# A change to a kernel

A Trainium2 kernel in raw Bass. Each change is traced through the code before it is run; then its result is given, and at the end why.

## The inputs

From the reference program:

~~~python
kernel_name = 'mk_gnn_ffn_d1_gnn_r8_70b83b'
~~~

The reference program's inputs, by name, type and shape:

~~~text
x: float32 [6250, 256]
src: int32 [106250]
dst: int32 [106250]
L0_gnn_W1: float32 [256, 512]
L0_gnn_b1: float32 [512]
L0_gnn_W2: float32 [512, 256]
L0_gnn_b2: float32 [256]
L0_ffn_router_w: float32 [8, 256]
L0_ffn_w1: float32 [8, 682, 256]
L0_ffn_w2: float32 [8, 256, 682]
L0_ffn_w3: float32 [8, 682, 256]
~~~

## The kernel

This version passes the check below. Parts that the changes do not touch are left out, as marked.

~~~python
import concourse.bass as bass
from concourse import mybir
from contextlib import ExitStack
RMAX = bass.bass_isa.ReduceOp.max
P = 128
N, C, H, E = 6250, 256, 682, 8
GH = 512
NT = (N + P - 1) // P
ROWS = NT * P
DUMP = ROWS
ALLR = ROWS + P
EDGES = 106250
GT = 8
EG = (EDGES + P * GT - 1) // (P * GT)
ET = EG * GT
QT = 4
NCOPY = 4
TG = 7
NG = NT // TG
HB = 3
FT = (2 * ROWS + E * (P - 1)) // P
MT = FT + 3
TAB = (E - 1) * ROWS + MT * P
HC = 341
KC = 6
KH = 114
W13 = 2 * 4 * HC
W2C = KC * C
W2B = E * W13
WCOLS = W2B + E * W2C
WCH = WCOLS // EG
SY, SX, SW, SH = 64.0, 64.0, 64.0, 4.0
EPS = 1e-5
assert NT == TG * NG and WCH * EG == WCOLS and EG % 2 == 0 and FT % 2 == 1 and NG == 7
def gnn_moe(nc, x, srcT, dstT, src_rows, gw1t, gb1t, gw2, gb2, rwt, wall, out):
    f32, f16, bf16 = mybir.dt.float32, mybir.dt.float16, mybir.dt.bfloat16
    i32, u32 = mybir.dt.int32, mybir.dt.uint32
    ALU, ACT, AX = mybir.AluOpType, mybir.ActivationFunctionType, mybir.AxisListType
    ds = bass.ds
    Offset = bass.IndirectOffsetOnAxis
    dram = lambda name, shape, dt: nc.dram_tensor(name, shape, dt).ap()
# ... lines 42 to 45 left out
    table = dram("table", (TAB, 2), i32)
# ... lines 47 to 49 left out
    with ExitStack() as ctx:
        sb = lambda name, shape, dt: ctx.enter_context(nc.sbuf_tensor(name, shape, dt))
        sem = lambda name: ctx.enter_context(nc.semaphore(name))
        WH = sb("WH", [P, WCOLS], f16)
        WL = sb("WL", [P, WCOLS], f16)
# ... lines 55 to 71 left out
        ident = sb("ident", [P, P], f32)
        before = sb("before", [P, P], f16)
        ones_h = sb("ones_h", [P, P], f16)
        ones_r = sb("ones_r", [1, P], f32)
        ones_b = sb("ones_b", [3, P], bf16)
# ... lines 77 to 81 left out
        src_i = sb("src_i", [P, ET], i32)
        src_f = sb("src_f", [P, ET], f32)
        dst_i = sb("dst_i", [P, ET], i32)
        loc_f = sb("loc_f", [P, ET], f32)
# ... lines 86 to 92 left out
        w12 = sb("w12", [P, 2, C], f32)
        b12 = sb("b12", [1, C], f32)
        brows = sb("brows", [3, C], bf16)
        b1col = sb("b1col", [P, 4], f32)
        b2row = sb("b2row", [1, C], f32)
        rw_sb = sb("rw_sb", [P, 2, E], f32)
        ROOM = 11520
        room = sb("room", [P, ROOM], f32)
        cur = [0]
        def take(words, dt, pattern=None, **sizes):
            v = room[:, cur[0]:cur[0] + words]
            cur[0] += words
            assert cur[0] <= ROOM, cur[0]
            if dt != f32:
                v = v.bitcast(dt)
            return v.rearrange(pattern, **sizes) if pattern else v
# ... lines 109 to 115 left out
        isdup = take(GT, f32)
        away = take(GT, f32)
        eidx = take(2 * GT, i32, "p (s k) -> p s k", s=2)
        gidx_b = take(1, i32)
        gw_a = room[:, 2 * GT * C:2 * GT * C + 8 * C].rearrange("p (j c) -> p j c", c=C)
        bsplit = room[0:1, 0:3 * C // 2].bitcast(bf16).rearrange("p (n c) -> p n c", n=3)
        cur[0] = 0
        hsum = take(HB * TG * C, f32, "p (s t c) -> p s t c", s=HB, t=TG)
        xres = take(2 * TG * C, f32, "p (s t c) -> p s t c", s=2, t=TG)
        xhat = take(TG * C, f32, "p (t c) -> p t c", t=TG)
        xT = take(2 * C, f32, "p (s k n) -> p s k n", s=2, k=2)
        hT = loc_f[:, 0:2 * C].rearrange("p (s k n) -> p s k n", s=2, k=2)
        cur[0] = 0
        xg = take(2 * C, f32, "p (s c) -> p s c", s=2)
        xTh = take(C, f16, "p (s k n) -> p s k n", s=2, k=2)
        xTl = take(C, f16, "p (s k n) -> p s k n", s=2, k=2)
        sg = take(2 * HC, f32, "p (s n) -> p s n", s=2)
        hb = take(KC * KH, f32)
        hTh = take(KC * P // 2, f16, "p (j n) -> p j n", j=KC)
        hTl = take(KC * P // 2, f16, "p (j n) -> p j n", j=KC)
        yg = take(C, f32)
        slots = take(2 * MT, i32, "p (i w) -> p i w", w=2)
        slotsf = slots.bitcast(f32)
# ... lines 139 to 145 left out
        exs = sb("exs", [P, TG, 8], f32)
        prb = sb("prb", [P, 4, TG], f32)
        oneh_e = sb("oneh_e", [P, 2, TG, E], f32)
        picked = sb("picked", [P, TG, E], f16)
        rank = sb("rank", [P, TG, E], f32)
        prod = sb("prod", [P, 2, TG, E], f32)
        place = sb("place", [P, 2, TG], f32)
        place_i = sb("place_i", [P, 2, TG], i32)
        base = sb("base", [P, E], f32)
        tok = sb("tok", [P, TG], f32)
        load_ = sb("load_", [P, TG, 2, 2], i32)
        loadf = load_[:, :, :, :].bitcast(f32)
        cnt = sb("cnt", [P, E], f32)
        cnt_i = sb("cnt_i", [P, E], i32)
        ntl = sb("ntl", [P, E], f32)
        tend = sb("tend", [P, E], f32)
        jump = sb("jump", [P, E], f32)
        tnum_i = sb("tnum_i", [P, MT], i32)
        tnum = sb("tnum", [P, MT], f32)
        past, acc_e, acc_r = (src_f[:, k * MT:(k + 1) * MT] for k in range(3))
        meta = sb("meta", [P, 3, MT], i32)
        gidx = sb("gidx", [P, 2], i32)
        sidx = sb("sidx", [P, 1], i32)
        ps = ctx.enter_context(nc.psum_tensor("ps", [P, 8, 512], f32))
# ... lines 170 to 208 left out
        s_h3 = [sem(f"s_h3{s}") for s in range(HB)]
        s_xr = [sem(f"s_xr{s}") for s in range(2)]
        s_ht = sem("s_ht")
        s_htc = sem("s_htc")
        s_z = sem("s_z")
        s_x2 = sem("s_x2")
        s_xn = sem("s_xn")
        s_xt = sem("s_xt")
        s_xtc = sem("s_xtc")
        s_lg = sem("s_lg")
        s_mx = sem("s_mx")
        s_ex = sem("s_ex")
        s_pk = sem("s_pk")
        s_rk = sem("s_rk")
        s_pos = sem("s_pos")
        s_scat = sem("s_scat")
        s_st = [sem(f"s_st{s}") for s in range(2)]
        s_sth = sem("s_sth")
        s_meta = sem("s_meta")
        s_slot = [sem(f"s_slot{s}") for s in range(2)]
        s_cp = sem("s_cp")
        s_xg = [sem(f"s_xg{s}") for s in range(2)]
# ... lines 231 to 243 left out
        ZW = 2560
        INIT_ALL = 16 * ((NCOPY - 1) * (ALLR // P * C // ZW) + 3 + 1 + 1 + 1 + 2 * NG)
        def part(v, i, n=1):
            return v[:, i:i + n] if isinstance(i, int) else v[:, ds(i, n)]
        def apart(eng):
            eng.nop(nofuse=True)
        def later(value):
            return not isinstance(value, int) or value > 0
        def turns(eng, body, count):
            body(0)
            with eng.Fori(1, count) as turn:
                body(turn)
        class Chain:
            def __init__(self, eng, s):
                self.eng, self.s, self.n, self.turn, self.start, self.steps = eng, s, 0, 0, 0, 0
            def __call__(self, ins):
                ins.then_inc(self.s, 1)
                self.n += 1
                self.eng.wait_ge(self.s, self.turn * self.steps + self.n)
                if self.steps:
                    apart(self.eng)
            def enter(self, turn, steps):
                if not self.steps:
                    self.start = self.n
                self.turn, self.steps, self.n = turn, steps, self.start
            def leave(self, count):
                assert self.n - self.start == self.steps, self.n - self.start
                self.n, self.turn, self.steps = self.start + count * self.steps, 0, 0
        @block.sync
        def _(sp):
            sp.dma_start(src_i[:, :], srcT).then_inc(s_in, 16)
            sp.dma_start(dst_i[:, :], dstT).then_inc(s_in, 16)
            sp.dma_start(srow_i, src_rows).then_inc(s_in, 16)
            for g in range(NG):
# ... lines 278 to 282 left out
            sp.dma_start(b2row[:, :], gb2).then_inc(s_gw, 16)
            sp.dma_start(rw_sb[:, :, :], rwt.rearrange("(k p) e -> p k e", p=P)).then_inc(s_gw, 16)
            sp.wait_ge(s_zero, 1)
            for r in range(1, NCOPY):
# ... lines 287 to 292 left out
            sp.wait_ge(s_tab, 1)
            sp.dma_start(table.rearrange("(p t) w -> p t w", p=P), tab_init).then_inc(s_init, 16)
            sp.wait_ge(s_srow, 1)
            sp.dma_start(srow_d.rearrange("w (p t) -> p w t", p=P), srow_h).then_inc(s_init, 16)
# ... lines 297 to 305 left out
            def group_loads(g, s):
                win = sp.value_load(part(win_i[0:1, :], g), min_val=0, max_val=N - 1)
                sp.dma_start(srow[0:2, s, :], part(srow_d, g * GT * P, GT * P)).then_inc(s_row[s], 16)
                with sp.If(wide == 0):
                    for k in range(GT):
                        sp.dma_start(ybuf[16 * k:16 * k + 16, s, 0, :],
                                     yhl[ds(win + 16 * k, 16), :]).then_inc(s_win[s], 16)
                sp.dma_start(wstage[:, s, :], wall[g] if isinstance(g, int)
                             else wall[ds(g, 1), :, :].rearrange("a p n -> p (a n)")).then_inc(s_wst[s], 16)
            for g in range(2):
                group_loads(g, g)
            with sp.Fori(0, EG // 2 - 1) as it:
                for s in range(2):
# ... lines 319 to 323 left out
                    group_loads(g + 2, s)
            for r in range(NCOPY):
                sp.wait_ge(s_add[r], 16 * (ET // NCOPY))
            sp.wait_ge(s_wl, EG)
            def sum_load(g):
                if g >= HB:
                    sp.wait_ge(s_ht, (g - HB + 1) * TG)
                sp.dma_start(hsum[:, g % HB, :, :], agg_t[0][:, g * TG:(g + 1) * TG, :])\
                    .then_inc(s_h0[g % HB], 16)
            sum_load(0)
            for g in range(NG):
                s, t = g % 2, slice(g * TG, (g + 1) * TG)
                if g + 1 < NG:
                    sum_load(g + 1)
                if g >= 2:
                    sp.wait_ge(s_xn, (g - 1) * TG)
                    sp.wait_ge(s_st[s], g // 2 * 16)
                sp.dma_start(xres[:, s, :, :], x_t[:, t, :]).then_inc(s_xr[s], 16)
            sp.wait_ge(s_meta, 1)
            sp.wait_ge(s_scat, 16 * 2 * NT)
            for s in range(2):
                sp.wait_ge(s_st[s], 16 * ((NG + 1 - s) // 2))
            sp.wait_ge(s_sth, 16 * NG)
            def slot_loads(it):
                for s in range(2):
                    i = it * 2 + s
                    row = sp.value_load(meta[0:1, 0, ds(i, 1)], min_val=0, max_val=TAB - P)
                    if later(it * 16):
                        sp.wait_ge(s_slot[s], it * 16)
                    apart(sp)
                    sp.dma_start(slots[:, ds(i, 1), :],
                                 table[ds(row, P), :].rearrange("(a p) w -> p a w", p=P)).then_inc(s_slot[s], 16)
            turns(sp, slot_loads, MT // 2)
            for s in range(2):
                sp.wait_ge(s_slot[s], MT // 2 * 16)
        @block.gpsimd
        def _(pool):
# ... lines 361 to 386 left out
            def edge_groups(it):
                for s in range(2):
                    g = it * 2 + s
                    with pool.If(wide == 1):
                        if later(g * 4):
                            pool.wait_ge(s_ob, g * 4)
                        for k in range(GT):
                            if later((it * GT + k) * 16):
                                pool.wait_ge(s_win[s], (it * GT + k) * 16)
                            pool.tensor_copy(gidx_b, dst_i[:, ds(g * GT + k, 1)]).then_inc(s_wcp, 1)
                            pool.wait_ge(s_wcp, g * GT + k + 1)
                            apart(pool)
                            pool.indirect_dma_start(ybuf[:, s, k, :], None, yhl[:, :],
                                                    Offset(ap=gidx_b, axis=0)).then_inc(s_win[s], 16)
                        pool.wait_ge(s_win[s], (it + 1) * GT * 16)
                    pool.wait_ge(s_idx, g + 1)
                    for k in range(GT):
# ... lines 404 to 406 left out
                        if later((g * (GT // NCOPY) + k // NCOPY) * 16):
                            pool.wait_ge(s_add[r], (g * (GT // NCOPY) + k // NCOPY) * 16)
                        apart(pool)
                        pool.indirect_dma_start(agg[r][:, :], Offset(ap=eidx[:, s, k:k + 1], axis=0),
# ... lines 411 to 415 left out
            for r in range(NCOPY):
                pool.wait_ge(s_add[r], 16 * (ET // NCOPY))
            def add_copy(g, r):
                s = g % HB
                if r == 1:
                    pool.wait_ge(s_h0[s], g // HB * 16 + 16)
                else:
                    pool.wait_ge(s_h3[s], (g // HB * (NCOPY - 1) + r - 1) * 16)
                pool.dma_start(hsum[:, s, :, :], agg_t[r][:, g * TG:(g + 1) * TG, :],
                               accum_op=ALU.add).then_inc(s_h3[s], 16)
            for step in range(NCOPY + HB - 1):
                for g in range(min(step + 1, HB + 1)):
                    if 1 <= step + 1 - g < NCOPY:
                        add_copy(g, step + 1 - g)
            for g in range(NG):
                pool.wait_ge(s_pos, g + 1)
                for t in range(TG):
                    for k in range(2):
                        pool.indirect_dma_start(table[:, :], Offset(ap=place_i[:, k, t:t + 1], axis=0),
                                                load_[:, t, k, :], None).then_inc(s_scat, 16)
                    if g + HB + 1 < NG and t in (0, 2, 4):
                        add_copy(g + HB + 1, 1 + t // 2)
            def fetch(i, s, seen, done, copies):
                pool.wait_ge(s_slot[s], seen)
                if later(done):
                    pool.wait_ge(p_x, done)
                pool.tensor_copy(gidx[:, s:s + 1], slots[:, i, 0:1] if isinstance(i, int)
                                 else slots[:, ds(i, 1), 0]).then_inc(s_cp, 1)
                pool.wait_ge(s_cp, copies)
                apart(pool)
                pool.indirect_dma_start(xg[:, s, :], None, xhat_d[:, :],
                                        Offset(ap=gidx[:, s:s + 1], axis=0)).then_inc(s_xg[s], 16)
            def add_out(i, copies):
                if later(i * 16):
                    pool.wait_ge(s_acc, i * 16)
                pool.tensor_copy(sidx[:, :], slots[:, i, 0:1] if isinstance(i, int)
                                 else slots[:, ds(i, 1), 0]).then_inc(s_cp, 1)
                pool.wait_ge(s_cp, copies)
                pool.wait_ge(d_y, i + 1)
                apart(pool)
                pool.indirect_dma_start(out[:, :], Offset(ap=sidx[:, :], axis=0), yg, None,
                                        bounds_check=ALLR - 1, oob_is_err=True,
                                        compute_op=ALU.add).then_inc(s_acc, 16)
# ... lines 459 to 461 left out
            for i in range(3):
                fetch(i, i % 2, i // 2 * 16 + 16, i - 1, i + 1)
            def tiles(it):
                for o in range(2):
                    i = it * 2 + 1 + o
                    fetch(i + 2, 1 - o, it * 16 + 32 + 16 * o, i + 1, it * 4 + 2 * o + 4)
                    add_out(i - 1, it * 4 + 2 * o + 5)
# ... lines 469 to 474 left out
        def _(pe):
# ... lines 476 to 481 left out
            for j in range(4):
                mm(ps[0:1, 2, 0:C], b1col[:, j:j + 1], gw_a[:, 4 + j, :], start=j == 0, stop=False)
            mm(ps[0:1, 2, 0:C], ones_r[0:1, 0:1], b2row[:, :], start=False, stop=True).then_inc(s_w12, 1)
            pe.wait_ge(s_w12c, 1)
            pe.wait_ge(s_edges, 1)
            wide = pe.value_load(wide_i[0:1, 0:1], min_val=0, max_val=1)
            def edge_groups(it):
                for s in range(2):
# ... lines 490 to 493 left out
                    for q in range(2):
                        mm(ps[:, q, :], mix[:, :], srow[0:2, s, q * QT * P:(q + 1) * QT * P],
                           start=True, stop=True).then_inc(s_bc, 1)
                    pe.wait_ge(s_one, g + 1)
                    if later(g):
# ... lines 499 to 510 left out
                    for j in range(GT // 2):
# ... lines 512 to 515 left out
                        for k in (2 * j, 2 * j + 1):
                            rows = ybuf[:, s, 0, :] if k == 0 else ybuf[:, s, ds(wide * k, 1), :]
                            m = msel[:, k // QT, (k % QT) * P:(k % QT + 1) * P]
                            for h in range(2):
                                y = rows[:, h * C:(h + 1) * C] if k == 0 else \
                                    rows[:, :, h * C:(h + 1) * C].rearrange("p a c -> p (a c)")
                                last = mm(ps[:, 4 + j % 2, (k % 2) * C:(k % 2 + 1) * C], m, y,
                                          start=h == 0, stop=h == 1)
                        last.then_inc(s_o, 1)
            turns(pe, edge_groups, EG // 2)
            def gnn_out(g):
                pe.wait_ge(s_h3[g % HB], (g // HB + 1) * 16 * (NCOPY - 1))
                if g:
                    pe.wait_ge(s_x2, g)
                def turn_sum(t):
                    n = g * TG + t
                    if n >= 2:
                        pe.wait_ge(s_htc, n - 1)
                    for k in range(2):
                        last = nc.tensor.transpose(ps[:, n % 2, k * P:(k + 1) * P],
                                                   hsum[:, g % HB, t, k * P:(k + 1) * P], ident[:, :])
                    last.then_inc(s_ht, 1)
                turn_sum(0)
                for t in range(TG):
                    if t + 1 < TG:
                        turn_sum(t + 1)
                    n = g * TG + t
                    pe.wait_ge(s_htc, n + 1)
                    z = ps[:, 2 + t // 2, (t % 2) * C:(t % 2 + 1) * C]
                    for k in range(2):
                        mm(z, hT[:, n % 2, k, :], w12[:, k, :], start=k == 0, stop=False)
                    last = mm(z, ones_b[:, :], brows[:, :], start=False, stop=True)
                    last.then_inc(s_z, 1)
            def router(g):
                if g:
                    pe.wait_ge(s_mx, g)
                def turn_x(t):
                    n = g * TG + t
                    if n >= 2:
                        pe.wait_ge(s_xtc, n - 1)
                    pe.wait_ge(s_xn, n + 1)
                    for k in range(2):
                        last = nc.tensor.transpose(ps[:, n % 2, k * P:(k + 1) * P],
                                                   xhat[:, t, k * P:(k + 1) * P], ident[:, :])
                    last.then_inc(s_xt, 1)
                turn_x(0)
                for t in range(TG):
                    if t + 1 < TG:
                        turn_x(t + 1)
                    n = g * TG + t
                    pe.wait_ge(s_xtc, n + 1)
                    for k in range(2):
                        last = mm(ps[:, 6, t * E:(t + 1) * E], xT[:, n % 2, k, :], rw_sb[:, k, :],
                                  start=k == 0, stop=k == 1)
                    last.then_inc(s_lg, 1)
            def ranks(g):
                pe.wait_ge(s_pk, g + 1)
                if g:
                    pe.wait_ge(s_pos, g)
                flat = picked[:, :, :].rearrange("p t e -> p (t e)")
                mm(ps[:, 7, 0:TG * E], before[:, :], flat, start=True, stop=False, skip_group_check=True)
                for d in range(1, TG):
                    mm(ps[:, 7, d * E:TG * E], ones_h[:, :], flat[:, 0:(TG - d) * E], start=False,
                       stop=d == TG - 1, skip_group_check=True)
                for t in range(TG):
                    last = mm(ps[:, 7, 64:64 + E], ones_h[:, :], picked[:, t, :], start=t == 0, stop=t == TG - 1)
                last.then_inc(s_rk, 1)
            pe.wait_ge(s_bias3, 16)
            gnn_out(0)
            gnn_out(1)
            router(0)
            for g in range(NG):
                if g + 2 < NG:
                    gnn_out(g + 2)
                ranks(g)
                if g + 1 < NG:
                    router(g + 1)
            def turn_tile(i, s, seen):
                pe.wait_ge(s_xg[s], seen)
                if later(i):
                    pe.wait_ge(d_x, i)
                for k in range(2):
                    last = nc.tensor.transpose(ps[:, 6, k * P:(k + 1) * P], xg[:, s, k * P:(k + 1) * P], ident[:, :])
                last.then_inc(p_x, 1)
            def hidden(i, s, halves, col, first):
                for c in halves:
                    if not first:
                        pe.wait_ge(d_h, i * 2 - 1 + c)
                    for k, (xp, wp) in enumerate(((xTh, WH), (xTh, WL), (xTl, WH))):
                        for kk in range(2):
                            for m in range(2):
                                o = kk * 4 * HC + c * 2 * HC + m * HC
                                last = mm(ps[:, 2 * c + m, 0:HC], xp[:, s, kk, :], wp[:, ds(col + o, HC)],
                                          start=k == 0 and kk == 0, stop=k == 2 and kk == 1)
                    last.then_inc(p_h, 1)
            def turn_h(i):
                pe.wait_ge(d_h, i * 2 + 2)
                if later(i * 2):
                    pe.wait_ge(d_t, i * 2)
                for j in range(KC):
                    last = nc.tensor.transpose(ps[0:KH, 4 + j // 3, (j % 3) * P:(j % 3 + 1) * P],
                                               hb[:, j * KH:(j + 1) * KH], ident[:, :])
                    if j % 3 == 2:
                        last.then_inc(p_t, 1)
            def output(i, col):
                pe.wait_ge(d_t, i * 2 + 2)
                if later(i):
                    pe.wait_ge(d_y, i)
                for j in range(KC):
                    for n, (hp, wp) in enumerate(((hTh, WH), (hTh, WL), (hTl, WH))):
                        last = mm(ps[:, 7, 0:C], hp[0:KH, j, :], wp[0:KH, ds(col + j * C, C)],
                                  start=j == 0 and n == 0, stop=j == KC - 1 and n == 2)
                last.then_inc(p_y, 1)
            def column(row, i):
                v = meta[0:1, row, i:i + 1] if isinstance(i, int) else meta[0:1, row, ds(i, 1)]
                return pe.value_load(v, min_val=0 if row == 1 else W2B,
                                     max_val=(E - 1) * W13 if row == 1 else W2B + (E - 1) * W2C)
# ... lines 633 to 637 left out
            hidden(0, 0, (1,), column(1, 0), True)
            def tiles(it):
                for o in range(2):
                    i = it * 2 + 1 + o
                    w13, w2 = column(1, i), column(2, i - 1)
                    turn_h(i - 1)
                    pe.wait_ge(d_x, i + 1)
                    hidden(i, 1 - o, (0,), w13, False)
                    turn_tile(i + 1, o, it * 16 + 32)
                    hidden(i, 1 - o, (1,), w13, False)
                    output(i - 1, w2)
# ... lines 649 to 652 left out
        def _(act):
            copy = lambda o, i, scale=1.0: nc.scalar.activation(o, i, ACT.Copy, scale=scale)
            act.wait_ge(s_w12, 1)
            copy(w12[:, :, :], ps[:, 0:2, 0:C])
            copy(b12[:, :], ps[0:1, 2, 0:C]).then_inc(s_w12c, 1)
            act.wait_ge(s_bias, 1)
            act.dma_start(brows[:, :], bsplit).then_inc(s_bias3, 16)
            def roots(n):
                act.wait_ge(s_var, n)
                nc.scalar.activation(rstd[:, :], mv[:, :, 1], ACT.Sqrt).then_inc(s_sd, 1)
            with act.Fori(0, NG) as g:
                roots(g + 1)
                act.wait_ge(s_yn, g + 1)
                copy(y_all[:, ds(g * TG, TG), 0:C], x_all[:, ds(g * TG, TG), :], SY).then_inc(s_yh, 1)
            act.wait_ge(s_init, INIT_ALL)
            def edge_groups(it):
                for s in range(2):
                    g = it * 2 + s
                    for q in range(2):
                        act.wait_ge(s_sel, g * 2 + q + 1)
                        copy(msel[:, q, :], ps[:, 2 + q, :]).then_inc(s_selc, 1)
                    if later(g):
                        act.wait_ge(s_free, g)
                    for j in range(GT // 2):
                        act.wait_ge(s_o, g * 4 + j + 1)
                        copy(obuf[:, s, 2 * j:2 * j + 2, :], ps[:, 4 + j % 2, :].rearrange("p (k c) -> p k c", k=2),
                             1.0 / SY).then_inc(s_ob, 1)
                    act.wait_ge(s_wst[s], it * 16 + 16)
                    copy(WH[:, ds(g * WCH, WCH)], wstage[:, s, :], SW).then_inc(s_wh, 1)
            turns(act, edge_groups, EG // 2)
            def sums(g, tiles):
                for n in range(g * TG + tiles[0], g * TG + tiles[1]):
                    act.wait_ge(s_ht, n + 1)
                    if n >= 2:
                        act.wait_ge(s_z, n - 1)
                    copy(hT[:, n % 2, :, :], ps[:, n % 2, 0:C]
                         .rearrange("p (k n) -> p k n", k=2)).then_inc(s_htc, 1)
            def store_x2(g):
                act.wait_ge(s_x2, g + 1)
                act.dma_start(out_t[:, g * TG:(g + 1) * TG, :], xres[:, g % 2, :, :]).then_inc(s_st[g % 2], 16)
            def router_in(g, tiles):
                for n in range(g * TG + tiles[0], g * TG + tiles[1]):
                    act.wait_ge(s_xt, n + 1)
                    if n >= 2:
                        act.wait_ge(s_lg, n - 1)
                    copy(xT[:, n % 2, :, :], ps[:, n % 2, 0:C]
                         .rearrange("p (k n) -> p k n", k=2)).then_inc(s_xtc, 1)
            act.wait_ge(s_bias3, 16)
            sums(0, (0, TG))
            store_x2(0)
            sums(1, (0, 3))
            roots(NG + 1)
            sums(1, (3, TG))
            store_x2(1)
            router_in(0, (0, 3))
            roots(NG + 2)
            router_in(0, (3, TG))
            for g in range(NG):
                act.dma_start(xhat_t[:, g * TG:(g + 1) * TG, :], xhat).then_inc(s_sth, 16)
                if g + 2 < NG:
                    sums(g + 2, (0, 4))
                act.wait_ge(s_mx, g + 1)
                nc.scalar.activation(exs[:, :, :], dif[:, :, :], ACT.Exp).then_inc(s_ex, 1)
                if g + 2 < NG:
                    sums(g + 2, (4, TG))
                    store_x2(g + 2)
                if g + 1 < NG:
                    router_in(g + 1, (0, 3))
                if g + 2 < NG:
                    roots(NG + g + 3)
                if g + 1 < NG:
                    router_in(g + 1, (3, TG))
            def high_x(i, s):
                act.wait_ge(p_x, i + 1)
                if not isinstance(i, int) or i > 1:
                    act.wait_ge(p_h, i * 2 - 2)
                copy(xTh[:, s, :, :], ps[:, 6, 0:C].rearrange("p (k n) -> p k n", k=2), SX).then_inc(a_x, 1)
            def high_h(i):
                for c in range(2):
                    act.wait_ge(p_t, i * 2 + c + 1)
                    if c == 0:
                        if later(i):
                            act.wait_ge(p_y, i)
                    copy(hTh[0:KH, 3 * c:3 * c + 3, :],
                         ps[0:KH, 4 + c, 0:3 * P].rearrange("p (j n) -> p j n", j=3)).then_inc(a_t, 1)
            def silu(i, c, first=False):
                act.wait_ge(p_h, i * 2 + c + 1)
                if not first:
                    act.wait_ge(d_h, i * 2 - 1 + c)
                nc.scalar.activation(sg[:, c, :], ps[:, 2 * c, 0:HC], ACT.Silu,
                                     scale=1.0 / (SX * SW)).then_inc(a_s, 1)
# ... lines 744 to 746 left out
            silu(0, 1, True)
            def tiles(it):
                for o in range(2):
                    i = it * 2 + 1 + o
                    high_h(i - 1)
                    silu(i, 0)
                    high_x(i + 1, o)
                    silu(i, 1)
# ... lines 755 to 757 left out
        def _(dve):
# ... lines 759 to 763 left out
            chain(v.tensor_scalar(t0, t0, P - 1, None, ALU.bitwise_and))
            v.tensor_scalar(t0, t0, DUMP, None, ALU.add).then_inc(s_tab, 1)
            dve.wait_ge(s_in, 48)
            chain(v.tensor_scalar(srow_s, srow_i, 6, None, ALU.logical_shift_right))
            chain(cp(srow_h[:, 0, :], srow_s))
            chain(v.tensor_scalar(srow_s, srow_i, 63, None, ALU.bitwise_and))
            cp(srow_h[:, 1, :], srow_s).then_inc(s_srow, 1)
            chain(cp(loc_f[:, :], dst_i[:, :]))
            grouped = loc_f[:, :].rearrange("p (g k) -> p g k", k=GT)
            v.tensor_reduce(ext[:, 0, :], grouped, AX.X, ALU.max)
            chain(v.tensor_reduce(ext[:, 1, :], grouped, AX.X, ALU.min))
            v.tensor_scalar(ext[:, 1, :], ext[:, 1, :], -1.0, None, ALU.mult).then_inc(s_ext, 1)
            dve.wait_ge(s_const, 1)
            cp(iota_f[:, :], iota_i[:, :])
# ... lines 778 to 805 left out
            def norms(src, n):
                for t in range(TG):
                    last = v.bn_stats(bst[:, t, :], src(t))
                chain(last)
                for t in range(TG):
                    last = v.bn_aggr(mv[:, t, :], bst[:, t, :])
                chain(last)
                v.tensor_scalar(mv[:, :, 1], mv[:, :, 1], EPS, None, ALU.add).then_inc(s_var, 1)
                dve.wait_ge(s_sd, n)
                chain(v.reciprocal(rstd[:, :], rstd[:, :]))
            def normed(out_, in_, t):
                return v.tensor_scalar(out_, in_, mv[:, t, 0:1], rstd[:, t:t + 1], ALU.subtract, ALU.mult)
            dve.wait_ge(s_x, 16 * NG)
            with dve.Fori(0, NG) as g:
# ... lines 820 to 826 left out
                v.scalar_tensor_tensor(y_all[:, ds(g * TG, TG), C:2 * C], x_all[:, ds(g * TG, TG), :], SY,
                                       y_all[:, ds(g * TG, TG), 0:C], ALU.mult, ALU.subtract).then_inc(s_yl, 1)
                chain.leave(NG)
            dve.wait_ge(s_init, INIT_ALL)
            def edge_groups(it):
                chain.enter(it, 2 * 3)
                for s in range(2):
# ... lines 834 to 853 left out
                    chain(v.tensor_tensor(away, away, src_f[:, ds(g * GT, GT)], ALU.add))
                    cp(eidx[:, s, :], away).then_inc(s_idx, 1)
                    dve.wait_ge(s_wh, g + 1)
                    v.scalar_tensor_tensor(WL[:, ds(g * WCH, WCH)], wstage[:, s, :], SW, WH[:, ds(g * WCH, WCH)],
                                           ALU.mult, ALU.subtract).then_inc(s_wl, 1)
            turns(dve, edge_groups, EG // 2)
            chain.leave(EG // 2)
            def over(col):
                return col.unsqueeze(2).broadcast_to([P, TG, E])
            def residual(g):
                dve.wait_ge(s_xr[g % 2], (g // 2 + 1) * 16)
                dve.wait_ge(s_z, (g + 1) * TG)
                z = ps[:, 2:6, :].rearrange("p b n -> p (b n)")[:, 0:TG * C].rearrange("p (t c) -> p t c", t=TG)
                v.tensor_tensor(xres[:, g % 2, :, :], z, xres[:, g % 2, :, :], ALU.add).then_inc(s_x2, 1)
            def statistics(g):
                dve.wait_ge(s_x2, g + 1)
                norms(lambda t: xres[:, g % 2, t, :], NG + g + 1)
            def normalize(g):
                if g:
                    dve.wait_ge(s_sth, g * 16)
                    dve.wait_ge(s_xt, g * TG)
                for t in range(TG):
                    normed(xhat[:, t, :], xres[:, g % 2, t, :], t).then_inc(s_xn, 1)
            def pick(g):
                dve.wait_ge(s_lg, (g + 1) * TG)
                logits = lambda t: ps[:, 6, t * E:(t + 1) * E]
                for t in range(TG):
                    last = v.max(mx[:, t, :], logits(t))
                chain(last)
                for t in range(TG):
                    last = v.max_index(mxi[:, t, :], mx[:, t, :], logits(t))
                chain(last)
                v.tensor_tensor(dif[:, :, :], mx[:, :, :], over(mx[:, :, 0]), ALU.subtract).then_inc(s_mx, 1)
                chain(cp(sel[:, :, :], mxi[:, :, 0:2].rearrange("p t k -> p k t")))
                for k in range(2):
                    last = v.tensor_tensor(oneh_e[:, k, :, :], iota_f[:, 0:E].unsqueeze(1).broadcast_to([P, TG, E]),
                                           over(sel[:, k, :]), ALU.is_equal)
                chain(last)
                v.tensor_tensor(picked[:, :, :], oneh_e[:, 0, :, :], oneh_e[:, 1, :, :], ALU.add).then_inc(s_pk, 1)
            def gates(g):
                dve.wait_ge(s_ex, g + 1)
                chain(v.tensor_reduce(prb[:, 0, :], exs[:, :, :], AX.X, ALU.add))
                chain(v.reciprocal(prb[:, 1, :], prb[:, 0, :]))
                v.tensor_tensor(prb[:, 2, :], exs[:, :, 1], prb[:, 1, :], ALU.mult)
                chain(v.tensor_tensor(prb[:, 1, :], exs[:, :, 0], prb[:, 1, :], ALU.mult))
                chain(v.tensor_tensor(prb[:, 3, :], prb[:, 1, :], prb[:, 2, :], ALU.add))
                chain(v.tensor_scalar(prb[:, 3, :], prb[:, 3, :], 1e-9, None, ALU.add))
                chain(v.reciprocal(prb[:, 0, :], prb[:, 3, :]))
                if g:
                    dve.wait_ge(s_scat, g * 16 * 2 * TG)
                for k in range(2):
                    v.tensor_tensor(loadf[:, :, k, 1], prb[:, 1 + k, :], prb[:, 0, :], ALU.mult)
                    last = cp(load_[:, :, k, 0], tok[:, :])
                chain(last)
                chain(v.tensor_scalar(tok[:, :], tok[:, :], float(TG * P), None, ALU.add))
            def places(g):
                dve.wait_ge(s_rk, g + 1)
                chain(v.tensor_tensor(rank[:, :, :], ps[:, 7, 0:TG * E].rearrange("p (t e) -> p t e", e=E),
                                      base[:, :].unsqueeze(1).broadcast_to([P, TG, E]), ALU.add))
                v.tensor_tensor(base[:, :], ps[:, 7, 64:64 + E], base[:, :], ALU.add)
                for k in range(2):
                    last = v.tensor_tensor(prod[:, k, :, :], oneh_e[:, k, :, :], rank[:, :, :], ALU.mult)
                chain(last)
                for k in range(2):
                    last = v.tensor_reduce(place[:, k, :], prod[:, k, :, :], AX.X, ALU.add)
                chain(last)
                cp(place_i[:, :, :], place[:, :, :]).then_inc(s_pos, 1)
            residual(0)
            statistics(0)
            normalize(0)
            residual(1)
            statistics(1)
            for g in range(NG):
                pick(g)
                if g + 1 < NG:
                    normalize(g + 1)
                gates(g)
                if g + 2 < NG:
                    residual(g + 2)
                places(g)
                if g + 2 < NG:
                    statistics(g + 2)
            dve.wait_ge(s_pos, NG)
            chain(v.tensor_scalar(cnt[:, :], iota_f[:, 0:E], -float(ROWS), float(P - 1), ALU.mult, ALU.add))
            chain(v.tensor_tensor(cnt[:, :], cnt[:, :], base[:, :], ALU.add))
            chain(cp(cnt_i[:, :], cnt[:, :]))
            chain(v.tensor_scalar(cnt_i[:, :], cnt_i[:, :], 7, None, ALU.logical_shift_right))
            chain(cp(ntl[:, :], cnt_i[:, :]))
            chain(v.tensor_scalar(jump[:, :], ntl[:, :], -float(P), float(ROWS), ALU.mult, ALU.add))
            chain(cp(tend[:, 0:1], ntl[:, 0:1]))
            for e in range(1, E):
# ... lines 945 to 955 left out
            def low_x(i, s):
                dve.wait_ge(a_x, i + 1)
                v.scalar_tensor_tensor(xTl[:, s, :, :], ps[:, 6, 0:C].rearrange("p (k n) -> p k n", k=2), SX,
                                       xTh[:, s, :, :],
                                       ALU.mult, ALU.subtract).then_inc(d_x, 1)
            def low_h(i):
                for c in range(2):
                    dve.wait_ge(a_t, i * 2 + c + 1)
                    if c == 0:
                        if later(i):
                            dve.wait_ge(p_y, i)
                    v.tensor_tensor(hTl[0:KH, 3 * c:3 * c + 3, :],
                                    ps[0:KH, 4 + c, 0:3 * P].rearrange("p (j n) -> p j n", j=3),
                                    hTh[0:KH, 3 * c:3 * c + 3, :], ALU.subtract).then_inc(d_t, 1)
            def gated(i, c):
                dve.wait_ge(a_s, i * 2 + c + 1)
                if later(i * 2):
                    dve.wait_ge(p_t, i * 2)
                v.scalar_tensor_tensor(hb[:, c * HC:(c + 1) * HC], ps[:, 2 * c + 1, 0:HC], SH / (SX * SW),
                                       sg[:, c, :], ALU.mult, ALU.mult).then_inc(d_h, 1)
            def weighed(i, s, turn):
                dve.wait_ge(p_y, i + 1)
                if later(i * 16):
                    dve.wait_ge(s_acc, i * 16)
                dve.wait_ge(s_slot[s], turn * 16 + 16)
                gate = slotsf[:, i, 1:2] if isinstance(i, int) else slotsf[:, ds(i, 1), 1]
                v.tensor_scalar(yg, ps[:, 7, 0:C], gate, 1.0 / (SH * SW), ALU.mult, ALU.mult).then_inc(d_y, 1)
            low_x(0, 0)
            gated(0, 0)
            low_x(1, 1)
            gated(0, 1)
            def tiles(it):
                for o in range(2):
                    i = it * 2 + 1 + o
                    low_h(i - 1)
                    gated(i, 0)
                    low_x(i + 1, o)
                    gated(i, 1)
                    weighed(i - 1, o, it)
# ... lines 995 to 997 left out
def kernel(**inputs):
# ... lines 999 to 1019 left out
    args = [nc.dram_tensor(k, v.shape, mybir.dt.from_np(v.dtype), kind="ExternalInput").ap()
            for k, v in arrays.items()]
    out = nc.dram_tensor("out_dram", (ALLR, C), mybir.dt.float32, kind="ExternalOutput").ap()
# ... lines 1023 to 1026 left out
~~~

## The check

Each version is built for the chip and then run in the instruction-level simulator with its race detector on. The run must end, and the outputs must be finite and agree with the reference within bounds. A version can fail by a data race, a semaphore race, a deadlock, NaN or inf, wrong values, a read of memory that it has not written, or a refusal by the build. The simulator fills memory that was never written with NaN and refuses most reads of bytes that still belong to an earlier tile.

## Change 1, to the kernel above

~~~diff
--- before.py
+++ after.py
@@ -18,6 +18,7 @@
 TG = 7
 NG = NT // TG
 HB = 3
+NP = (TG + 1) // 2
 FT = (2 * ROWS + E * (P - 1)) // P
 MT = FT + 3
 TAB = (E - 1) * ROWS + MT * P
@@ -123,8 +124,9 @@
         hsum = take(HB * TG * C, f32, "p (s t c) -> p s t c", s=HB, t=TG)
         xres = take(2 * TG * C, f32, "p (s t c) -> p s t c", s=2, t=TG)
         xhat = take(TG * C, f32, "p (t c) -> p t c", t=TG)
-        xT = take(2 * C, f32, "p (s k n) -> p s k n", s=2, k=2)
-        hT = loc_f[:, 0:2 * C].rearrange("p (s k n) -> p s k n", s=2, k=2)
+        pair = lambda t: t[:, 0:2 * C].rearrange("p (t k n) -> p t k n", t=2, k=2)
+        xT = [pair(take(2 * C, f32)), pair(src_i[:, :].bitcast(f32))]
+        hT = [pair(loc_f), pair(dst_i[:, :].bitcast(f32))]
         cur[0] = 0
         xg = take(2 * C, f32, "p (s c) -> p s c", s=2)
         xTh = take(C, f16, "p (s k n) -> p s k n", s=2, k=2)
@@ -150,11 +152,11 @@
         rank = sb("rank", [P, TG, E], f32)
         prod = sb("prod", [P, 2, TG, E], f32)
         place = sb("place", [P, 2, TG], f32)
-        place_i = sb("place_i", [P, 2, TG], i32)
+        place_i = sb("place_i", [P, 2, 2, TG], i32)
         base = sb("base", [P, E], f32)
         tok = sb("tok", [P, TG], f32)
-        load_ = sb("load_", [P, TG, 2, 2], i32)
-        loadf = load_[:, :, :, :].bitcast(f32)
+        load_ = sb("load_", [P, 2, TG, 2, 2], i32)
+        loadf = load_[:, :, :, :, :].bitcast(f32)
         cnt = sb("cnt", [P, E], f32)
         cnt_i = sb("cnt_i", [P, E], i32)
         ntl = sb("ntl", [P, E], f32)
@@ -221,7 +223,7 @@
         s_pk = sem("s_pk")
         s_rk = sem("s_rk")
         s_pos = sem("s_pos")
-        s_scat = sem("s_scat")
+        s_scat = [sem(f"s_scat{s}") for s in range(2)]
         s_st = [sem(f"s_st{s}") for s in range(2)]
         s_sth = sem("s_sth")
         s_meta = sem("s_meta")
@@ -327,7 +329,7 @@
             sp.wait_ge(s_wl, EG)
             def sum_load(g):
                 if g >= HB:
-                    sp.wait_ge(s_ht, (g - HB + 1) * TG)
+                    sp.wait_ge(s_ht, (g - HB + 1) * NP)
                 sp.dma_start(hsum[:, g % HB, :, :], agg_t[0][:, g * TG:(g + 1) * TG, :])\
                     .then_inc(s_h0[g % HB], 16)
             sum_load(0)
@@ -340,8 +342,8 @@
                     sp.wait_ge(s_st[s], g // 2 * 16)
                 sp.dma_start(xres[:, s, :, :], x_t[:, t, :]).then_inc(s_xr[s], 16)
             sp.wait_ge(s_meta, 1)
-            sp.wait_ge(s_scat, 16 * 2 * NT)
             for s in range(2):
+                sp.wait_ge(s_scat[s], 16 * 2 * TG * ((NG + 1 - s) // 2))
                 sp.wait_ge(s_st[s], 16 * ((NG + 1 - s) // 2))
             sp.wait_ge(s_sth, 16 * NG)
             def slot_loads(it):
@@ -431,8 +433,8 @@
                 pool.wait_ge(s_pos, g + 1)
                 for t in range(TG):
                     for k in range(2):
-                        pool.indirect_dma_start(table[:, :], Offset(ap=place_i[:, k, t:t + 1], axis=0),
-                                                load_[:, t, k, :], None).then_inc(s_scat, 16)
+                        pool.indirect_dma_start(table[:, :], Offset(ap=place_i[:, g % 2, k, t:t + 1], axis=0),
+                                                load_[:, g % 2, t, k, :], None).then_inc(s_scat[g % 2], 16)
                     if g + HB + 1 < NG and t in (0, 2, 4):
                         add_copy(g + HB + 1, 1 + t // 2)
             def fetch(i, s, seen, done, copies):
@@ -523,50 +525,57 @@
                                           start=h == 0, stop=h == 1)
                         last.then_inc(s_o, 1)
             turns(pe, edge_groups, EG // 2)
-            def gnn_out(g):
-                pe.wait_ge(s_h3[g % HB], (g // HB + 1) * 16 * (NCOPY - 1))
-                if g:
-                    pe.wait_ge(s_x2, g)
-                def turn_sum(t):
-                    n = g * TG + t
+            def pair_of(j):
+                return range(2 * j, min(2 * j + 2, TG))
+            def gnn_out(g, pairs):
+                def turn_sums(j):
+                    n = g * NP + j
                     if n >= 2:
                         pe.wait_ge(s_htc, n - 1)
-                    for k in range(2):
-                        last = nc.tensor.transpose(ps[:, n % 2, k * P:(k + 1) * P],
-                                                   hsum[:, g % HB, t, k * P:(k + 1) * P], ident[:, :])
+                    for i, t in enumerate(pair_of(j)):
+                        for k in range(2):
+                            last = nc.tensor.transpose(ps[:, n % 2, (2 * i + k) * P:(2 * i + k + 1) * P],
+                                                       hsum[:, g % HB, t, k * P:(k + 1) * P], ident[:, :])
                     last.then_inc(s_ht, 1)
-                turn_sum(0)
-                for t in range(TG):
-                    if t + 1 < TG:
-                        turn_sum(t + 1)
-                    n = g * TG + t
+                if pairs[0] == 0:
+                    pe.wait_ge(s_h3[g % HB], (g // HB + 1) * 16 * (NCOPY - 1))
+                    turn_sums(0)
+                    if g:
+                        pe.wait_ge(s_x2, g)
+                for j in range(*pairs):
+                    if j + 1 < NP:
+                        turn_sums(j + 1)
+                    n = g * NP + j
                     pe.wait_ge(s_htc, n + 1)
-                    z = ps[:, 2 + t // 2, (t % 2) * C:(t % 2 + 1) * C]
-                    for k in range(2):
-                        mm(z, hT[:, n % 2, k, :], w12[:, k, :], start=k == 0, stop=False)
-                    last = mm(z, ones_b[:, :], brows[:, :], start=False, stop=True)
+                    for i, t in enumerate(pair_of(j)):
+                        z = ps[:, 2 + j, i * C:(i + 1) * C]
+                        for k in range(2):
+                            mm(z, hT[n % 2][:, i, k, :], w12[:, k, :], start=k == 0, stop=False)
+                        last = mm(z, ones_b[:, :], brows[:, :], start=False, stop=True)
                     last.then_inc(s_z, 1)
             def router(g):
                 if g:
                     pe.wait_ge(s_mx, g)
-                def turn_x(t):
-                    n = g * TG + t
+                def turn_x(j):
+                    n = g * NP + j
                     if n >= 2:
                         pe.wait_ge(s_xtc, n - 1)
-                    pe.wait_ge(s_xn, n + 1)
-                    for k in range(2):
-                        last = nc.tensor.transpose(ps[:, n % 2, k * P:(k + 1) * P],
-                                                   xhat[:, t, k * P:(k + 1) * P], ident[:, :])
+                    for i, t in enumerate(pair_of(j)):
+                        pe.wait_ge(s_xn, g * TG + t + 1)
+                        for k in range(2):
+                            last = nc.tensor.transpose(ps[:, n % 2, (2 * i + k) * P:(2 * i + k + 1) * P],
+                                                       xhat[:, t, k * P:(k + 1) * P], ident[:, :])
                     last.then_inc(s_xt, 1)
                 turn_x(0)
-                for t in range(TG):
-                    if t + 1 < TG:
-                        turn_x(t + 1)
-                    n = g * TG + t
+                for j in range(NP):
+                    if j + 1 < NP:
+                        turn_x(j + 1)
+                    n = g * NP + j
                     pe.wait_ge(s_xtc, n + 1)
-                    for k in range(2):
-                        last = mm(ps[:, 6, t * E:(t + 1) * E], xT[:, n % 2, k, :], rw_sb[:, k, :],
-                                  start=k == 0, stop=k == 1)
+                    for i, t in enumerate(pair_of(j)):
+                        for k in range(2):
+                            last = mm(ps[:, 6, t * E:(t + 1) * E], xT[n % 2][:, i, k, :], rw_sb[:, k, :],
+                                      start=k == 0, stop=k == 1)
                     last.then_inc(s_lg, 1)
             def ranks(g):
                 pe.wait_ge(s_pk, g + 1)
@@ -581,13 +590,15 @@
                     last = mm(ps[:, 7, 64:64 + E], ones_h[:, :], picked[:, t, :], start=t == 0, stop=t == TG - 1)
                 last.then_inc(s_rk, 1)
             pe.wait_ge(s_bias3, 16)
-            gnn_out(0)
-            gnn_out(1)
+            gnn_out(0, (0, NP))
+            gnn_out(1, (0, NP))
             router(0)
             for g in range(NG):
                 if g + 2 < NG:
-                    gnn_out(g + 2)
+                    gnn_out(g + 2, (0, 1))
                 ranks(g)
+                if g + 2 < NG:
+                    gnn_out(g + 2, (1, NP))
                 if g + 1 < NG:
                     router(g + 1)
             def turn_tile(i, s, seen):
@@ -680,48 +691,47 @@
                     act.wait_ge(s_wst[s], it * 16 + 16)
                     copy(WH[:, ds(g * WCH, WCH)], wstage[:, s, :], SW).then_inc(s_wh, 1)
             turns(act, edge_groups, EG // 2)
-            def sums(g, tiles):
-                for n in range(g * TG + tiles[0], g * TG + tiles[1]):
-                    act.wait_ge(s_ht, n + 1)
+            def turned(g, pairs, ready, read, out_, done):
+                for j in range(*pairs):
+                    n = g * NP + j
+                    act.wait_ge(ready, n + 1)
                     if n >= 2:
-                        act.wait_ge(s_z, n - 1)
-                    copy(hT[:, n % 2, :, :], ps[:, n % 2, 0:C]
-                         .rearrange("p (k n) -> p k n", k=2)).then_inc(s_htc, 1)
+                        act.wait_ge(read, n - 1)
+                    w = min(2, TG - 2 * j)
+                    copy(out_[n % 2][:, 0:w, :, :], ps[:, n % 2, 0:w * C]
+                         .rearrange("p (t k n) -> p t k n", t=w, k=2)).then_inc(done, 1)
+            def sums(g, pairs):
+                turned(g, pairs, s_ht, s_z, hT, s_htc)
+            def router_in(g, pairs):
+                turned(g, pairs, s_xt, s_lg, xT, s_xtc)
             def store_x2(g):
                 act.wait_ge(s_x2, g + 1)
                 act.dma_start(out_t[:, g * TG:(g + 1) * TG, :], xres[:, g % 2, :, :]).then_inc(s_st[g % 2], 16)
-            def router_in(g, tiles):
-                for n in range(g * TG + tiles[0], g * TG + tiles[1]):
-                    act.wait_ge(s_xt, n + 1)
-                    if n >= 2:
-                        act.wait_ge(s_lg, n - 1)
-                    copy(xT[:, n % 2, :, :], ps[:, n % 2, 0:C]
-                         .rearrange("p (k n) -> p k n", k=2)).then_inc(s_xtc, 1)
             act.wait_ge(s_bias3, 16)
-            sums(0, (0, TG))
+            sums(0, (0, NP))
             store_x2(0)
-            sums(1, (0, 3))
+            sums(1, (0, 2))
             roots(NG + 1)
-            sums(1, (3, TG))
+            sums(1, (2, NP))
             store_x2(1)
-            router_in(0, (0, 3))
+            router_in(0, (0, 2))
             roots(NG + 2)
-            router_in(0, (3, TG))
+            router_in(0, (2, NP))
             for g in range(NG):
                 act.dma_start(xhat_t[:, g * TG:(g + 1) * TG, :], xhat).then_inc(s_sth, 16)
                 if g + 2 < NG:
-                    sums(g + 2, (0, 4))
+                    sums(g + 2, (0, 1))
                 act.wait_ge(s_mx, g + 1)
                 nc.scalar.activation(exs[:, :, :], dif[:, :, :], ACT.Exp).then_inc(s_ex, 1)
                 if g + 2 < NG:
-                    sums(g + 2, (4, TG))
+                    sums(g + 2, (1, NP))
                     store_x2(g + 2)
                 if g + 1 < NG:
                     router_in(g + 1, (0, 3))
                 if g + 2 < NG:
                     roots(NG + g + 3)
                 if g + 1 < NG:
-                    router_in(g + 1, (3, TG))
+                    router_in(g + 1, (3, NP))
             def high_x(i, s):
                 act.wait_ge(p_x, i + 1)
                 if not isinstance(i, int) or i > 1:
@@ -862,7 +872,7 @@
                 return col.unsqueeze(2).broadcast_to([P, TG, E])
             def residual(g):
                 dve.wait_ge(s_xr[g % 2], (g // 2 + 1) * 16)
-                dve.wait_ge(s_z, (g + 1) * TG)
+                dve.wait_ge(s_z, (g + 1) * NP)
                 z = ps[:, 2:6, :].rearrange("p b n -> p (b n)")[:, 0:TG * C].rearrange("p (t c) -> p t c", t=TG)
                 v.tensor_tensor(xres[:, g % 2, :, :], z, xres[:, g % 2, :, :], ALU.add).then_inc(s_x2, 1)
             def statistics(g):
@@ -871,11 +881,11 @@
             def normalize(g):
                 if g:
                     dve.wait_ge(s_sth, g * 16)
-                    dve.wait_ge(s_xt, g * TG)
+                    dve.wait_ge(s_xt, g * NP)
                 for t in range(TG):
                     normed(xhat[:, t, :], xres[:, g % 2, t, :], t).then_inc(s_xn, 1)
             def pick(g):
-                dve.wait_ge(s_lg, (g + 1) * TG)
+                dve.wait_ge(s_lg, (g + 1) * NP)
                 logits = lambda t: ps[:, 6, t * E:(t + 1) * E]
                 for t in range(TG):
                     last = v.max(mx[:, t, :], logits(t))
@@ -899,11 +909,11 @@
                 chain(v.tensor_tensor(prb[:, 3, :], prb[:, 1, :], prb[:, 2, :], ALU.add))
                 chain(v.tensor_scalar(prb[:, 3, :], prb[:, 3, :], 1e-9, None, ALU.add))
                 chain(v.reciprocal(prb[:, 0, :], prb[:, 3, :]))
-                if g:
-                    dve.wait_ge(s_scat, g * 16 * 2 * TG)
+                if g >= 2:
+                    dve.wait_ge(s_scat[g % 2], g // 2 * 16 * 2 * TG)
                 for k in range(2):
-                    v.tensor_tensor(loadf[:, :, k, 1], prb[:, 1 + k, :], prb[:, 0, :], ALU.mult)
-                    last = cp(load_[:, :, k, 0], tok[:, :])
+                    v.tensor_tensor(loadf[:, g % 2, :, k, 1], prb[:, 1 + k, :], prb[:, 0, :], ALU.mult)
+                    last = cp(load_[:, g % 2, :, k, 0], tok[:, :])
                 chain(last)
                 chain(v.tensor_scalar(tok[:, :], tok[:, :], float(TG * P), None, ALU.add))
             def places(g):
@@ -917,7 +927,7 @@
                 for k in range(2):
                     last = v.tensor_reduce(place[:, k, :], prod[:, k, :, :], AX.X, ALU.add)
                 chain(last)
-                cp(place_i[:, :, :], place[:, :, :]).then_inc(s_pos, 1)
+                cp(place_i[:, g % 2, :, :], place[:, :, :]).then_inc(s_pos, 1)
             residual(0)
             statistics(0)
             normalize(0)
@@ -928,10 +938,9 @@
                 if g + 1 < NG:
                     normalize(g + 1)
                 gates(g)
+                places(g)
                 if g + 2 < NG:
                     residual(g + 2)
-                places(g)
-                if g + 2 < NG:
                     statistics(g + 2)
             dve.wait_ge(s_pos, NG)
             chain(v.tensor_scalar(cnt[:, :], iota_f[:, 0:E], -float(ROWS), float(P - 1), ALU.mult, ALU.add))
~~~

### Trace

1. The diff, hunk by hunk.
 - `NP` = 4 is new.
 - `xT`, `hT` become lists of two pair buffers. They sit in `room`, `src_i`, `loc_f` and `dst_i`.
 - `place_i`, `load_` gain a slot dimension.
 - `s_scat` becomes two semaphores.
 - `sum_load` counts `s_ht` in pairs.
 - SP's final scatter wait is split by slot.
 - Pool's scatter reads slot `g % 2`.
 - PE's `gnn_out`, `router` work on pairs in banks 0/1. `gnn_out` takes a range, and its `s_x2` wait moves below the first transposes.
 - PE's loop puts `ranks(g)` between two parts of `gnn_out(g + 2)`.
 - ACT's `turned` replaces two copy loops, with new split points.
 - DVE's waits use `NP`, `gates` and `places` use slots, and `places(g)` moves above `residual(g + 2)`.

2. Sizes. NT = 49, NG = 7, EG = 107273 // 1024 = 104, ET = 832. A pair buffer is 2*C = 512 words, so it fits in the 832-word `src_i`, `dst_i`, `loc_f`. In `room`: hsum 5376 + xres 3584 + xhat 1792 + one pair 512 = 11264, at most 11520. The old `xT` also took 512. Other SBUF growth: 14 words in `place_i` and 28 in `load_` per partition. The bitcasts keep 4-byte elements, and fp32 ScalarE writes and PE reads of SBUF are legal.

3. Are `dst_i` or `src_i` still being read when ACT overwrites them? Pool's `gidx_b` copy reads `dst_i` in `edge_groups` and is waited on through `s_wcp`. Pool then waits for all `s_add` before issuing `add_copy`, and PE's first transposes wait `s_h3`, ACT's copy waits `s_ht`. DVE's edge work reaches Pool through `s_idx`. So every edge-phase read precedes the first pair write. `src_i` is written later still, after `s_xt`. The later `past`, `acc_e`, `acc_r` use `src_f`, not `src_i`. Part of `edge_groups` is left out, but this chain covers any read inside it that leads to `s_idx`.

4. Pair shapes and banks. `turn_sums(j)` writes columns 0:512 of bank `n % 2` for j = 0..2; for j = 3, t = 6 only, columns 0:256. ACT uses w = 2, 2, 2, 1 and reads exactly `w * C`. Each copy writes `out_[n % 2][:, 0:w]`, and PE reads only i < w. z goes to bank 2+j, column i*256: t = 6 lands in bank 5, columns 0:256, matching `residual`'s flattened view of 1792 columns. Nothing unwritten is read.

5. Reuse of banks 0/1. For n >= 2, PE waits `s_htc >= n - 1`, so pair n-2 was copied before its bank is rewritten. NP is even, so each group begins on bank 0. Could a router transpose hit a bank that ACT is still copying for `gnn_out`? The last j waits `s_htc >= n + 1`, so all copies are finished when `gnn_out` ends; `router` ends likewise on `s_xtc`. In the split, `gnn_out(2, (0, 1))` transposes n = 8 and 9, waits htc 9, and leaves pair 9 in bank 1 uncopied. `ranks(0)` uses bank 7 only, then n = 10 goes to bank 0 after htc >= 9. No same-bank overlap arises.

6. The moved `s_x2` wait: `turn_sums(0)` touches only bank 0, free by step 5. The z matmuls, into banks 2 to 5, still follow the wait. For group 2 PE waits `s_x2 >= 2`, `residual(1)` finished. The second call, `(1, NP)`, skips the wait but follows the first on the same queue.

7. hT and xT slots: ACT waits `read >= n - 1`, so pair n-2 was consumed. `s_z`, `s_lg` are raised by the pair's last matmul, and matmuls complete in program order, as the Trainium skill's TensorE page says. One increment per pair therefore covers both tiles.

8. Deadlock, startup. PE `gnn_out(1)`: n = 4 transposes, waits `s_x2 >= 1`; DVE `residual(0)` needs `s_z >= 4`, reached by group 0. ACT `sums(1, (0, 2))` needs `s_ht` 5, 6 and `s_z` 3, 4. Then `roots(8)` meets `statistics(0)`; `sums(1, (2, 4))` lets `residual(1)` see `s_z` 8. `router(0)` has `s_xn` from `normalize(0)`, and `roots(9)` meets `statistics(1)`.

9. Deadlock, g = 0. PE's first part needs ACT's `sums(2, (0, 1))`, which ACT issues before its `s_mx` wait. DVE `pick(0)` has `s_lg` 4; `normalize(1)` has `s_sth` 16 and `s_xt` 4; `gates(0)` gets `s_ex` 1. `places(0)` needs `s_rk`, and `ranks(0)` precedes PE's remaining pairs. Does `residual(2)` then receive `s_z` 12? ACT's `sums(2, (1, 4))` follows the Exp and PE issues `(1, NP)` after ranks, so it does. `store_x2(2)` proceeds. `router_in(1, (0, 3))` asks `s_xt` 5..7 and `s_lg` up to 5; PE `router(1)` has `s_mx` 1 and the xn of `normalize(1)`. `roots(10)` meets `statistics(2)`, and pair 3 follows. At g = 1, `gnn_out(3)` needs `s_x2` 3, given by that `residual(2)`. The same pattern runs to g = 4; at g = 5 and 6 the guarded pieces vanish together on PE, ACT and DVE.

10. Loads and Pool. `sum_load(3)` waits `s_ht >= 4`, all of group 0's transposes, so the hsum slot is free; `sum_load(6)` waits 16. Pool's `add_copy(4, 1)` in g = 0 needs `sum_load(4)`, whose predecessors are `xres(2)` (`s_xn` 7, first store) and `s_ht` 8, all reached earlier. `add_copy(6, 1)` in g = 2 needs `xres(4)`: `s_xn` 21 and `s_st[0]` 32, from `normalize(2)` and `store_x2(2)`, earlier than `places(2)`. No cycle.

11. Scatter slots. `gates(2)` waits `s_scat[0] >= 224`: 14 scatters of 16, exactly group 0, and group 2's scatters cannot begin until a later `s_pos`. `gates(6)` waits 672. `place_i` is written after `gates` on the same engine, so the wait protects it too. SP's final totals are 224*4 = 896 and 224*3 = 672, matching groups 0,2,4,6 and 1,3,5. Each wait is met by complete sets only.

12. The DVE reorder: `pick(g + 1)` rewrites `picked` after `places(g)` has waited `s_rk`; bank 7 is rewritten after `s_pos`. Banks 2 to 5 stay protected by `s_x2` although `residual` runs later. `normalize(g)` waits `s_xt >= g * 4`, the whole previous router, before writing xhat. `pick` waits 4 per group, the right `s_lg`.

13. Weighing. No step left a fault standing. The riskiest new access is ACT writing hT into `dst_i`; Pool's `pool.wait_ge(s_add[r], 16 * (ET // NCOPY))` before `add_copy`, with PE's `s_h3` wait, closes it. Next is the split around `ranks`, closed by the order in step 9. Some uncertainty rests in left-out lines. The forecast is that the version passes.

Verdict before the run: it passes the check (chance of passing: 86 in 100).

### Result

The version passed the check.

## Why change 1 passed

A near version failed with a semaphore race:

~~~text
SemaphoreRace: DVE (I-5079) waits for semaphore $165 s_scat >= 224, which can be met by Pool (I-1370) (incremented it to 176), Pool (I-1373) (incremented it to 192), Pool (I-1376) (incremented it to 208), Pool (I-1379) (incremented it to 224) and also by Pool (I-1370) (incremented it to 176), Pool (I-1373) (incremented it to 192), Pool (I-1376) (incremented it to 208), Pool (I-1379) (incremented it to 224), Pool (I-1383) (incremented it to 240), Pool (I-1386) (incremented it to 256), Pool (I-1391) (incremented it to 272), Pool (I-1394) (incremented it to 288), Pool (I-1397) (incremented it to 304), Pool (I-1400) (incremented it to 320), Pool (I-1428) (incremented it to 448): on hardware the  [cut]
~~~

From that version to this one:

~~~diff
--- before.py
+++ after.py
@@ -224,5 +224,5 @@
         s_rk = sem("s_rk")
         s_pos = sem("s_pos")
-        s_scat = sem("s_scat")
+        s_scat = [sem(f"s_scat{s}") for s in range(2)]
         s_st = [sem(f"s_st{s}") for s in range(2)]
         s_sth = sem("s_sth")
@@ -343,6 +343,6 @@
                 sp.dma_start(xres[:, s, :, :], x_t[:, t, :]).then_inc(s_xr[s], 16)
             sp.wait_ge(s_meta, 1)
-            sp.wait_ge(s_scat, 16 * 2 * NT)
             for s in range(2):
+                sp.wait_ge(s_scat[s], 16 * 2 * TG * ((NG + 1 - s) // 2))
                 sp.wait_ge(s_st[s], 16 * ((NG + 1 - s) // 2))
             sp.wait_ge(s_sth, 16 * NG)
@@ -435,5 +435,5 @@
                     for k in range(2):
                         pool.indirect_dma_start(table[:, :], Offset(ap=place_i[:, g % 2, k, t:t + 1], axis=0),
-                                                load_[:, g % 2, t, k, :], None).then_inc(s_scat, 16)
+                                                load_[:, g % 2, t, k, :], None).then_inc(s_scat[g % 2], 16)
                     if g + HB + 1 < NG and t in (0, 2, 4):
                         add_copy(g + HB + 1, 1 + t // 2)
@@ -911,5 +911,5 @@
                 chain(v.reciprocal(prb[:, 0, :], prb[:, 3, :]))
                 if g >= 2:
-                    dve.wait_ge(s_scat, (g - 1) * 16 * 2 * TG)
+                    dve.wait_ge(s_scat[g % 2], g // 2 * 16 * 2 * TG)
                 for k in range(2):
                     v.tensor_tensor(loadf[:, g % 2, :, k, 1], prb[:, 1 + k, :], prb[:, 0, :], ALU.mult)
~~~

The riskiest point is reuse of the doubled `load_` and `place_i` slots, because two groups of scatters can now be in flight. `gates(2)` rewrites slot 0, so it must know that group 0's 14 scatters have ended. Group 1's may be running: `places(1)` has already raised `s_pos` to 2.

The near version kept one `s_scat` and waited `(g - 1) * 16 * 2 * TG`, 224 at g = 2. The message names that wait. The set ending at 224 matches group 0; the second set adds increments from 240 to 448, which likely belong to group 1. Those increments could fill the count while a group 0 scatter is unfinished, so the number does not say whose scatters ended.

Here `then_inc(s_scat[g % 2], 16)` and `dve.wait_ge(s_scat[g % 2], g // 2 * 16 * 2 * TG)` separate the slots. At 224, `s_scat[0]` can hold only group 0's increments, since group 2's need `s_pos` 3, raised by `places(2)` after `gates(2)`. SP's final waits, 896 and 672, are full totals.

The message supplies the race. The Trainium skill's DMA page supplies the rule: one semaphore per in-flight slot, not one per stream. A chip run of either version was not run.

The trace in hindsight. The forecast was right. Step 11 decided the case: `gates(2)` needs 224 on `s_scat[0]`, 14 scatters of 16, and group 2's scatters wait for a later `s_pos`. It closes exactly the race that the near version shows, although the closing section ranked the `dst_i` reuse as riskier. The result settles the deadlock doubts of steps 8 to 10 for the simulator. Step 3 rested partly on left-out lines of `edge_groups`, and said so.

To carry over. When a buffer that DMAs read is doubled so that two groups can be in flight, check that every increment that a wait does not count is ordered after the wait or after the increments that it counts, as a completion semaphore for each slot arranges here.
